# A change to a kernel

A Trainium2 kernel in raw Bass. Each change is traced through the code before it is run; then its result is given, and at the end why.

## The inputs

The reference program's inputs, by name, type and shape:

~~~text
x: float32 [1, 128, 256]
ctx_1024: float32 [1, 12544, 256]
mask_SxS2_ik0: int32 [128, 12544]
mask_BxSxS2_ff0: float32 [1, 128, 12544]
L0_xattn_W: float32 [256, 512]
L0_xattn_b: float32 [256]
L0_attn_ln_g: float32 [256]
L0_attn_ln_b: float32 [256]
L0_attn_W_qkv: float32 [256, 768]
L0_attn_b_qkv: float32 [768]
L0_attn_W_gate: float32 [256, 256]
L0_attn_b_gate: float32 [256]
L0_attn_W_proj: float32 [256, 256]
L0_attn_b_proj: float32 [256]
L0_ffn_Wg: float32 [8, 256]
L0_ffn_W1: float32 [8, 704, 256]
L0_ffn_W2: float32 [8, 704, 256]
L0_ffn_W3: float32 [8, 256, 704]
L1_xattn_w_sim: float32 [768]
L1_xattn_b_sim: float32 [1]
L1_xattn_W_qv: float32 [1024, 256]
L1_xattn_b_qv: float32 [256]
L1_attn_Wk: float32 [256, 256]
L1_attn_Wq: float32 [256, 256]
L1_attn_Wv: float32 [256, 256]
L1_attn_Wu: float32 [256, 256]
L1_attn_kln_w: float32 [16]
L1_attn_kln_b: float32 [16]
L1_attn_qln_w: float32 [16]
L1_attn_qln_b: float32 [16]
L1_ffn_ln_gamma: float32 [256]
L1_ffn_ln_beta: float32 [256]
L1_ffn_fc1_q: int32 [256, 1024]
L1_ffn_fc1_scales: float32 [2, 1024]
L1_ffn_fc1_bias: float32 [1024]
L1_ffn_fc2_q: int32 [1024, 256]
L1_ffn_fc2_scales: float32 [8, 256]
L1_ffn_fc2_bias: float32 [256]
L2_xattn_Wq: float32 [256, 256]
L2_xattn_bq: float32 [256]
L2_xattn_Wk: float32 [256, 256]
L2_xattn_bk: float32 [256]
L2_xattn_Wv: float32 [256, 256]
L2_xattn_bv: float32 [256]
L2_xattn_Wo: float32 [256, 256]
L2_xattn_bo: float32 [256]
L2_attn_Wq: float32 [256, 256]
L2_attn_Wk: float32 [256, 256]
L2_attn_Wv: float32 [256, 256]
L2_attn_Wo: float32 [256, 256]
L2_ffn_gate_w: float32 [8, 256]
L2_ffn_expert_bias: float32 [8]
L2_ffn_w_up: float32 [8, 1024, 256]
L2_ffn_w_down: float32 [8, 256, 1024]
L3_xattn_Wq: float32 [256, 256]
L3_xattn_Wk: float32 [256, 256]
L3_xattn_Wv: float32 [256, 256]
L3_xattn_Wo: float32 [256, 256]
L3_attn_q: float32 [256]
L3_attn_k: float32 [256]
L3_attn_log_decay: float32 [16]
L3_attn_norm_weight: float32 [256]
L3_attn_o_w: float32 [256, 256]
L3_ffn_gate_w: float32 [8, 256]
L3_ffn_wi_gate: float32 [8, 1024, 256]
L3_ffn_wi_up: float32 [8, 1024, 256]
L3_ffn_wo: float32 [8, 256, 1024]
~~~

## The kernel

This version passes the check below. Parts that the changes do not touch are left out, as marked.

~~~python
from contextlib import ExitStack
import numpy as np
import concourse.bass as bass
import concourse.mybir as mybir
F32 = mybir.dt.float32
F32R = mybir.dt.float32r
I32 = mybir.dt.int32
ALU = mybir.AluOpType
ACT = mybir.ActivationFunctionType
X = mybir.AxisListType.X
P = 128
D = 256
# ... lines 13 to 24 left out
BANK = 512
E = 8
# ... lines 27 to 31 left out
LAYERS = ["L0x", "L0a", "L0f", "L1x", "L1a", "L1f", "L2x", "L2a", "L2f", "L3x", "L3a", "L3f"]
# ... lines 33 to 36 left out
PACKS = {
    "L0x": dict(w1=512, w2=512, b=256),
# ... lines 39 to 41 left out
    "L1a": dict(qkv=1536, proj=512, ln_w=512, ln_b=512),
    "L1f": dict(ln_g=256, ln_b=256, b1=1024, b2=256),
    "L2x": dict(wq=512, wk=512, wv=512, proj=512, bq=256, bk=2, bv=256, b_out=256),
# ... lines 45 to 52 left out
NORM2 = {"dve": ["var2", "x2", "x2T"], "pool": ["rstd2"], "pe": ["x2T_ps"], "act": []}
TAIL = {"dve": ["o", "oT"], "pool": [], "pe": ["oT_ps", "out"], "act": []}
def stage_lists(layers):
    lists = {e: [] for e in ("pe", "dve", "act", "pool")}
    def add(layer, **stages):
        for e, names in stages.items():
            lists[e] += [f"{layer}.{n}" for n in names]
    for layer in layers:
# ... lines 61 to 70 left out
                dve=["neg", "qk", "qblk", *[f"AT{b}" for b in range(4)]], act=["elu"])
            add(layer, **TAIL)
        elif layer == "L1a":
            add(layer, pe=["qkv_ps", "qkT_ps", *[f"{n}{b}" for n in ("S", "turned") for b in range(4)], "num_ps"],
# ... lines 75 to 80 stand in the diff
        elif layer == "L1x":
            add(layer, dve=["A", "AT", "max", "gmax", "bat", "f", "fT"], pe=["AT_ps", "hc_ps", "fT_ps", "out"],
# ... lines 83 to 89 stand in the diff
                add(layer, dve=["abs", "onep", "ln", "decays"], act=["e", "ln1p", "decay"])
            add(layer, **TAIL)
        elif layer == "L0f":
            add(layer, pe=["logit"], dve=["weights"])
# ... lines 94 to 98 left out
        add(layer, dve=["end"])
# ... lines 100 to 109 left out
KEPT = {"L2x": [0 if c == 1 else 7 if c == WHOLE else 2 for c in range(7)], "L3x": [0] * 7}
KEY_STEPS = [(hf, nb) for hf in range(KD) for nb in range(KEY_UNITS)]
VALUE_STEPS = {"L2x": {0: 2, 2: 3, 3: 4, 4: 5, 6: 6}, "L3x": {j: j for j in range(VALUE_UNITS)}}
# ... lines 113 to 146 left out
HELD = [(c, b) for c in range(NC) for b in range(KEPT["L2x"][c])]
# ... lines 148 to 153 left out
def build(nc, a, layers=LAYERS):
    ctx = ExitStack()
    with ctx:
# ... lines 157 to 160 left out
        S4 = ctx.enter_context(nc.psum_tensor("S4", [P, 4, BANK], F32))
        T2 = ctx.enter_context(nc.psum_tensor("T2", [P, 2, BANK], F32))
        O2 = ctx.enter_context(nc.psum_tensor("O2", [P, 2, BANK], F32))
        S4f = S4[:, :, :].rearrange("p b n -> p (b n)")
        x = sb("x", [P, D])
        xn = sb("xn", [P, D])
        x2 = sb("x2", [P, D])
        xT = sb("xT", [P, KD, P])
        x2T = sb("x2T", [P, KD, P])
# ... lines 170 to 185 left out
        fb = wide[:, 0:2 * 3 * KD * 1024].rearrange("p (b n) -> p b n", b=2)
# ... lines 187 to 213 left out
        hid = arena[:, 0:1024]
        hidT = arena[:, 1024:2048].rearrange("p (t n) -> p t n", t=E)
# ... lines 216 to 227 left out
        yacc = arena[:, 4224:4480]
# ... lines 229 to 234 left out
        def pk(layer, name, k=None):
            at = 0
            for n, w in PACKS[layer].items():
                if n == name:
                    break
                at += w
            piece = packs[LAYERS.index(layer) % 2][:, at:at + w]
            return piece.rearrange("p (k n) -> p k n", k=k) if k else piece
# ... lines 243 to 255 left out
        rank, both = take(8), take(16)
# ... lines 257 to 266 left out
        def done(e, ins, name):
            assert STAGES[e][counted[e]] == name, (e, name, STAGES[e][counted[e]])
            counted[e] += 1
            ins.then_inc(stages[e], 1)
        def need(eng, e, name):
            eng.wait_ge(stages[e], STAGES[e].index(name) + 1)
# ... lines 273 to 278 left out
        def packed(eng, layer):
            eng.wait_ge(pack_in[LAYERS.index(layer) % 2], 16 * (layers.index(layer) // 2 + 1))
        L = {}
        def sems(layer, *names):
            L[layer] = {n: sem(f"{layer}_{n}") for n in names}
        for layer in layers:
# ... lines 285 to 296 left out
            elif layer == "L1f":
                sems(layer, "q_in")
# ... lines 299 to 313 left out
        def _(sp):
# ... lines 315 to 350 left out
            def load_quantised(layer):
                for b in range(2):
                    sp.dma_start(fb[:, b, 0:2048].bitcast(I32), a[f"fc{b + 1}_q"]).then_inc(L[layer]["q_in"], 16)
                    sp.dma_start(fb[:, b, 2048:4096], a[f"fc{b + 1}_scales"]).then_inc(L[layer]["q_in"], 16)
            def load_early(of):
# ... lines 356 to 358 left out
                if of == "L3x":
                    sp.wait_ge(L["L2x"]["s_taken"], 4 * PAIRS)
                    load_early_weights(of, s["early_in"])
            for i, layer in enumerate(layers):
# ... lines 363 to 500 left out
                if i + 1 < len(layers) and layers[i + 1] != "L3f" and (layers[i + 1] in FF or layers[i + 1] == "L1f"):
# ... lines 502 to 504 left out
                if i + 2 < len(layers) and layers[i + 1] not in ("L1x", "L2x", "L3x") and layers[i + 2] != "L3f":
# ... lines 506 to 510 left out
        def _(pool):
            def power(layer, stage, of, t, out):
                need(pool, "dve", f"{layer}.{of}")
                done("pool", nc.gpsimd.tensor_tensor(out, t, minus_half[:, 0:t.shape[1]], ALU.pow), f"{layer}.{stage}")
            nc.gpsimd.memset(minus_half[:, :], -0.5).then_inc(filled, 1)
            pool.wait_ge(filled, 1)
            for layer in layers:
                power(layer, "rstd", "var", mv[:, 1:2], rstd)
                if layer in ("L0a", "L1f"):
# ... lines 520 to 529 left out
        def _(pe):
            mm = nc.tensor.matmul
            def transposes(out, src, n, w=P):
                for t in range(n):
                    last = nc.tensor.transpose(out[0:w, t * P:(t + 1) * P], src[:, t * w:(t + 1) * w], ident)
                return last
            def product(out, lhsT, rhs, n=KD):
                for k in range(n):
                    last = mm(out, lhsT[:, k, :], rhs[:, k, :], start=(k == 0), stop=(k == n - 1))
                return last
            def warm(bank, n):
                for _ in range(n):
                    mm(bank[:, 0:P], ident, ident, start=True, stop=True)
            def early(of, b, bank, free=0):
                s = L[of]
                if b == 0:
                    pe.wait_ge(s["early_in"], 48 if of == "L3x" else 32)
                if free:
                    pe.wait_ge(s["early_taken"], free)
                for t in (2 * b, 2 * b + 1):
                    half, at = divmod(t, TB // 2)
                    for k in range(KD):
                        last = mm(bank[:, (t % 2) * D:(t % 2 + 1) * D], ctx_in[:, half, k, at * P:(at + 1) * P],
                                  early_wv[:, k, :], start=(k == 0), stop=(k == KD - 1))
                last.then_inc(s["early_ready"], 1)
            def after(n, bank, free=0):
# ... lines 556 to 562 left out
                for t in (2 * b, 2 * b + 1):
                    part, at = divmod(t, TB // 2)
                    for k in range(KD):
                        last = mm(bank[:, (t % 2) * D:(t % 2 + 1) * D], chunk[:, part, k, at * P:(at + 1) * P],
                                  early_wv[:, k, :], start=(k == 0), stop=(k == KD - 1))
                last.then_inc(s["after_ready"], 1)
            def norm(layer):
                if layer == "L3a":
                    return
                if layer == "L0a":
                    after(0, S4[:, 2])
                    warm(T2[:, 0], 3)
                elif layer == "L2a":
                    early("L3x", 1, O2[:, 1])
                    warm(T2[:, 0], 3)
# ... lines 578 to 583 stand in the diff
                done("pe", transposes(T2[:, 0], xn, KD), f"{layer}.xnT")
            def norm2(layer):
# ... lines 586 to 591 stand in the diff
                done("pe", transposes(T2[:, 1], x2, KD), f"{layer}.x2T_ps")
            def tail(layer, wait):
                if layer == "L2x":
                    early("L3x", 0, S4[:, 0])
                elif layer == "L2a":
                    early("L3x", 5, O2[:, 0])
                else:
                    warm(S4[:, 0], wait)
                if layer == "L2a":
                    pe.wait_ge(L["L3x"]["early_taken"], 5)
                need(pe, "dve", f"{layer}.o")
                done("pe", transposes(T2[:, 1], x2, KD), f"{layer}.oT_ps")
                need(pe, "dve", f"{layer}.oT")
                if layer == "L2a":
                    pe.wait_ge(L["L3x"]["early_taken"], 6)
                done("pe", product(O2[:, 0, 0:D], oT, pk(layer, "proj", KD)), f"{layer}.out")
            def qkv(layer, src, wait):
                w = pk(layer, "qkv", KD)
                if layer == "L2a":
                    pe.wait_ge(L["L3x"]["early_taken"], 1)
                product(S4[:, 0], src, w[:, :, 0:2 * D])
                done("pe", product(S4[:, 1, 0:D], src, w[:, :, 2 * D:3 * D]), f"{layer}.qkv_ps")
# ... lines 614 to 617 left out
                if layer == "L1a":
                    for b, bank in enumerate((T2[:, 1], O2[:, 0], O2[:, 1], T2[:, 1])):
                        early("L2x", b, bank, max(b - 2, 0))
                elif layer == "L2a":
                    early("L3x", 2, T2[:, 1])
                warm(S4[:, 2], wait)
                need(pe, "dve", f"{layer}.qk")
                done("pe", transposes(T2[:, 0], work, 2 * KD), f"{layer}.qkT_ps")
            def heads_products(layer, stage):
                for b in range(4):
                    done("pe", mm(S4[:, b], halfT[:, b // 2, :], blk[:, 4 * b:4 * b + 4, :], start=True, stop=True),
                         f"{layer}.{stage}{b}")
            def cross(layer):
                s = L[layer]
                plan = PLANS[layer]
                wq, wk, wv = (pk(layer, n, KD) for n in ("wq", "wk", "wv"))
# ... lines 634 to 637 left out
                def key_unit(c, hf, nb):
# ... lines 639 to 641 left out
                    for k in range(KD):
                        last = mm(ring(plan, u)[:, 0:HC // 2], wk[:, k, hf * P:(hf + 1) * P],
# ... lines 644 to 646 left out
                def value_unit(c, b):
# ... lines 648 to 650 left out
                    for t in (2 * b, 2 * b + 1):
                        half, at = divmod(t, TB // 2)
                        for k in range(KD):
                            last = mm(ring(plan, u)[:, (t % 2) * D:(t % 2 + 1) * D], ctx_in[:, half, k, at * P:(at + 1) * P],
                                      wv[:, k, :], start=(k == 0), stop=(k == KD - 1))
                    last.then_inc(s["t_ready"], 1)
                def scores(m, half):
# ... lines 658 to 662 left out
                    for n0, n1 in ((0, BANK), (BANK, HC)):
                        for i in range(2):
                            own = slice(HR * i, HR * (i + 1))
                            last = mm(S4f[:, i * 2 * BANK + n0:i * 2 * BANK + n1], q4[own, j, :],
# ... lines 667 to 680 left out
                def multiply(m):
                    c, j = divmod(m, NP)
                    if j == 0:
                        if c == EARLY:
                            pe.wait_ge(s["early_taken"], VALUE_UNITS)
# ... lines 686 to 741 left out
            def dispatched(layer):
# ... lines 743 to 765 left out
                def turn(p):
                    pe.wait_ge(s["h_ready"], p + 1)
                    for j in range(2):
                        transposes(T2[:, j], hid[:, j * BANK:(j + 1) * BANK], 4).then_inc(s["t_ready"], 1)
# ... lines 770 to 798 left out
            def experts(layer):
# ... lines 800 to 812 left out
                def expert(e, b, n, first=False):
# ... lines 814 to 822 left out
                    for j in range(2):
                        for t, rows in tiles(layer)[4 * j:4 * j + 4]:
                            last = nc.tensor.transpose(T2[0:rows, j, t % 4 * P:(t % 4 + 1) * P],
                                                       hid[:, t * P:t * P + rows], ident)
# ... lines 827 to 834 left out
            for layer in layers:
                norm(layer)
                packed(pe, layer)
                if layer == "L0x":
                    need(pe, "dve", f"{layer}.xT")
                    for k in range(KD):
                        mm(O2[:, 0, 0:D], xT[:, k, :], pk(layer, "w1", KD)[:, k, :], start=(k == 0), stop=False)
# ... lines 842 to 845 left out
                    for u, (c, b) in enumerate(PASSING):
# ... lines 847 to 850 left out
                        for t in (2 * b, 2 * b + 1):
                            for k in range(KD):
                                last = mm(S4[:, u % 4, (t % 2) * D:(t % 2 + 1) * D], first[:, k, t * P:(t + 1) * P],
                                          early_wv[:, k, :], start=(k == 0), stop=(k == KD - 1))
                        last.then_inc(s["held_ready"], 1)
                    warm(T2[:, 1], 3)
                    need(pe, "dve", f"{layer}.mean")
                    for k in range(KD):
                        last = mm(O2[:, 0, 0:D], x2T[:, k, :], pk(layer, "w2", KD)[:, k, :], start=False,
                                  stop=(k == KD - 1))
                    done("pe", last, f"{layer}.out")
                elif layer == "L0a":
                    norm2(layer)
                    need(pe, "dve", f"{layer}.xT")
                    done("pe", product(O2[:, 0, 0:D], xT, pk(layer, "gate", KD)), f"{layer}.gate_ps")
                    need(pe, "dve", f"{layer}.x2T")
                    qkv(layer, x2T, 1)
                elif layer in ("L1a", "L2a"):
                    need(pe, "dve", f"{layer}.xT")
                    qkv(layer, xT, 2)
                if layer in ("L0a", "L2a"):
                    if layer == "L2a":
                        early("L3x", 3, O2[:, 1], 2)
                        early("L3x", 4, T2[:, 1], 3)
                    else:
                        pe.wait_ge(L["L0x"]["after_taken"], len(AFTER))
                        warm(O2[:, 1], 11)
                    need(pe, "dve", f"{layer}.qblk")
                    heads_products(layer, "A")
                    if layer == "L2a":
                        pe.wait_ge(L["L3x"]["early_taken"], 4)
                    for b in range(4):
                        need(pe, "dve", f"{layer}.AT{b}")
                        for h in range(4 * b, 4 * b + 4):
                            last = mm(O2[:, 1, h * (DH + 1):(h + 1) * (DH + 1)], mats3[:, h, :], vaug[:, h, :],
# ... lines 886 to 888 left out
                elif layer == "L1a":
                    pe.wait_ge(L["L2x"]["early_taken"], 4)
                    warm(O2[:, 1], 11)
                    need(pe, "dve", f"{layer}.kblk")
                    heads_products(layer, "S")
                    warm(T2[:, 1], 4)
                    for b in range(4):
                        need(pe, "act", f"{layer}.p{b}")
                        done("pe", transposes(S4[:, b], mats[:, b * BANK:(b + 1) * BANK], 4), f"{layer}.turned{b}")
                        if b:
                            need(pe, "act", f"{layer}.pT{b - 1}")
                            for h in range(4 * b - 4, 4 * b):
                                last = mm(O2[:, 1, h * DH:(h + 1) * DH], matsT3[:, h, :], vaug[:, h, 0:DH],
                                          start=True, stop=True)
                    need(pe, "act", f"{layer}.pT3")
                    for h in range(12, H):
                        last = mm(O2[:, 1, h * DH:(h + 1) * DH], matsT3[:, h, :], vaug[:, h, 0:DH],
# ... lines 906 to 908 left out
                elif layer == "L3a":
                    warm(S4[:, 0], 13)
                    need(pe, "dve", f"{layer}.V")
                    for h in range(H):
                        last = mm(O2[:, 1, h * DH:(h + 1) * DH], decays[:, h, :], vaug[:, h, 0:DH],
                                  start=True, stop=True)
                    done("pe", last, f"{layer}.num_ps")
                    tail(layer, 13)
# ... lines 917 to 940 stand in the diff
                    need(pe, "dve", f"{layer}.xT")
                    if layer == "L2f":
                        pe.wait_ge(L["L3x"]["early_taken"], VALUE_UNITS)
                    done("pe", product(O2[:, 0, 0:E], xT, pk(layer, "gate", KD)), f"{layer}.logit")
                    (dispatched if layer == "L3f" else experts)(layer)
                elif layer == "L1x":
                    s = L[layer]
                    warm(O2[:, 1], 9)
                    need(pe, "dve", f"{layer}.A")
                    done("pe", transposes(T2[:, 1], x2, KD), f"{layer}.AT_ps")
                    need(pe, "dve", f"{layer}.AT")
                    def sim(n, q, first=False):
# ... lines 953 to 955 left out
                        for n0, n1 in ((0, BANK), (BANK, HC)):
                            for k in range(KD):
                                last = mm(S4f[:, q % 2 * 2 * BANK + n0:q % 2 * 2 * BANK + n1], x2T[:, k, :],
# ... lines 959 to 975 left out
                    def multiply(n):
                        pe.wait_ge(s[f"nat_in{n % 4}"], 16 * (n // 4 + 1))
                        for t in range(TH):
                            if t in (0, 4):
                                pe.wait_ge(s["t_act" if t else "t_dve"], n + 1)
                            last = mm(O2[:, 0, 0:D], pT[:, 2 * (n % 2) + t // 4, t % 4 * P:(t % 4 + 1) * P],
# ... lines 982 to 984 left out
                    warm(T2[:, 1], 20)
                    turn(0)
                    for n in range(1, 2 * NC):
                        turn(n)
                        multiply(n - 1)
                        if n == 2:
                            need(pe, "dve", f"{layer}.bat")
                            done("pe", mm(O2[:, 1, 0:D + 1], sc[:, 2, 0:P], work[:, 512:512 + D + 1], start=True, stop=True),
                                 f"{layer}.hc_ps")
                    multiply(2 * NC - 1)
                    warm(T2[:, 0], 3)
                    need(pe, "dve", f"{layer}.f")
                    warm(T2[:, 0], 6)
# ... lines 998 to 1000 left out
                    warm(T2[:, 0], 3)
                    need(pe, "dve", f"{layer}.fT")
                    w = pk(layer, "w_qv", 8)
                    fT = arena[:, 1024:1024 + 768].rearrange("p (k n) -> p k n", k=6)
                    for k in range(8):
                        last = mm(O2[:, 1, 0:D], xT[:, k, :] if k < 2 else fT[:, k - 2, :], w[:, k, :],
# ... lines 1007 to 1009 left out
        def _(act):
            def cross(layer):
                s = L[layer]
                plan = PLANS[layer]
                bias = pk(layer, "bk") if layer == "L2x" else None
                def key_unit(c, hf, nb):
# ... lines 1016 to 1023 left out
                    if bias is None:
                        ins = nc.scalar.activation(dst, src, ACT.Copy)
# ... lines 1026 to 1028 left out
                def value_unit(c, b):
# ... lines 1030 to 1033 left out
                    nc.scalar.activation(vv[:, c % 2, 2 * b:2 * b + 2, :].rearrange("p t n -> p (t n)"), ring(plan, u),
                                         ACT.Copy).then_inc(s["t_act"], 1)
                def take_turned(m, g):
# ... lines 1037 to 1040 left out
                    nc.scalar.activation(pT2[:, g * BANK:(g + 1) * BANK], ring(plan, u), ACT.Copy).then_inc(s["t_act"], 1)
                def take_quad(quad):
# ... lines 1043 to 1045 left out
                    nc.scalar.activation(o_sb[:, :], O2[:, 1, :], ACT.Copy).then_inc(s["o_taken"], 1)
# ... lines 1047 to 1095 left out
            def dispatched(layer):
                s = L[layer]
                need(act, "pe", f"{layer}.tokens")
                done("act", nc.scalar.activation(tokensT[:, 1], T2[:, 1], ACT.Copy), f"{layer}.tokens")
                for p in range(E // 2):
                    act.wait_ge(s["g_ready"], 2 * p + 1)
                    nc.scalar.activation(gated.rearrange("p (i n) -> p i n", i=2), S4[:, 0:2], ACT.Silu) \
                        .then_inc(s["act_done"], 1)
                    if p == 0:
                        need(act, "pe", f"{layer}.back")
                        done("act", nc.scalar.activation(backT, T2[:, 0], ACT.Copy), f"{layer}.back")
                    act.wait_ge(s["t_ready"], 2 * p + 2)
                    nc.scalar.activation(hidT[:, 4:8, :].rearrange("p t n -> p (t n)"), T2[:, 1], ACT.Copy) \
                        .then_inc(s["t_act"], 1)
            def experts(layer):
# ... lines 1111 to 1113 left out
                fn = ACT.Silu if layer in GATED else ACT.Gelu
                def expert(e):
# ... lines 1116 to 1120 left out
                    last = nc.scalar.activation(hidT[:, 4:4 + len(full), :].rearrange("p t n -> p (t n)"),
                                                T2[:, 1, 0:len(full) * P], ACT.Copy)
                    for t, rows in tiles(layer)[4 + len(full):]:
                        last = nc.scalar.activation(hidT[0:rows, t, :], T2[0:rows, 1, t % 4 * P:(t % 4 + 1) * P],
                                                    ACT.Copy)
# ... lines 1126 to 1129 left out
            def take_early(of, b, bank):
                s = L[of]
                act.wait_ge(s["early_ready"], b + 1)
                nc.scalar.activation(vv[:, EARLY % 2, 2 * b:2 * b + 2, :].rearrange("p t n -> p (t n)"), bank,
                                     ACT.Copy).then_inc(s["early_taken"], 1)
            for layer in layers:
                if layer == "L0x":
# ... lines 1137 to 1139 left out
                    for c in range(NC):
                        act.wait_ge(s[f"second_in{c % 3}"], 16 * (c // 3 + 1))
                        half = bufs[c % 3].rearrange("p (h k n) -> p h k n", h=2, k=KD)[:, 1]
                        for k in range(KD):
                            nc.scalar.activation(half[:, k], half[:, k], ACT.Copy,
                                                 accum_out=parts4[:, c, 1, k:k + 1]).then_inc(s["second_summed"], 1)
                elif layer == "L0a":
                    def take_after(n, bank):
                        act.wait_ge(L["L0x"]["after_ready"], n + 1)
                        nc.scalar.activation(held(AFTER[n]), bank, ACT.Copy).then_inc(L["L0x"]["after_taken"], 1)
# ... lines 1150 to 1152 left out
                    done("act", nc.scalar.activation(x2[:, :], x2[:, :], ACT.Sigmoid, accum_out=row), f"{layer}.sig")
# ... lines 1154 to 1165 left out
                elif layer == "L1a":
                    for b, bank in enumerate((T2[:, 1], O2[:, 0], O2[:, 1])):
                        take_early("L2x", b, bank)
                    need(act, "dve", f"{layer}.var2")
                    done("act", nc.scalar.activation(head_b, head_a, ACT.Sqrt), f"{layer}.std2")
                    take_early("L2x", 3, T2[:, 1])
                    def soft(b):
                        need(act, "dve", f"{layer}.sm{b}")
                        piece = mats[:, b * BANK:(b + 1) * BANK]
                        done("act", nc.scalar.activation(piece, piece, ACT.Exp), f"{layer}.p{b}")
                    def take_turned(b):
                        need(act, "pe", f"{layer}.turned{b}")
                        done("act", nc.scalar.activation(matsT[:, b * BANK:(b + 1) * BANK], S4[:, b], ACT.Copy),
                             f"{layer}.pT{b}")
                    soft(0)
                    for b in range(1, 4):
                        soft(b)
# ... lines 1183 to 1192 stand in the diff
                    if layer == "L2f":
                        take_early("L3x", 6, T2[:, 1])
                    if layer != "L0f":
                        need(act, "dve", f"{layer}.logit")
                        done("act", nc.scalar.activation(prob, prob, ACT.Exp, accum_out=row), f"{layer}.prob")
                    (dispatched if layer == "L3f" else experts)(layer)
                elif layer == "L1x":
                    s = L[layer]
                    need(act, "dve", f"{layer}.max")
                    for n in range(2 * NC):
# ... lines 1203 to 1213 left out
                        nc.scalar.activation(pT[:, 2 * (n % 2) + 1, 0:(TH - 4) * P], T2[:, 1, 0:(TH - 4) * P], ACT.Copy) \
                            .then_inc(s["t_act"], 1)
        @block.vector
        def _(dve):
            V = nc.vector
            def link(ins):
                owned["dve"] += 1
                ins.then_inc(own["dve"], 1)
                dve.wait_ge(own["dve"], owned["dve"])
# ... lines 1223 to 1227 left out
            def variance(src, layer, stage):
                link(V.bn_stats(stats, src))
                link(V.bn_aggr(mv, stats))
                done("dve", V.tensor_scalar(mv[:, 1:2], mv[:, 1:2], 1e-5, None, ALU.add), f"{layer}.{stage}")
            def scaled(out, src):
                return V.tensor_scalar(out, src, mv[:, 0:1], rstd, ALU.subtract, ALU.mult)
# ... lines 1234 to 1242 left out
            def norm2(layer):
                packed(dve, layer)
                variance(xn[:, :], layer, "var2")
                need(dve, "pool", f"{layer}.rstd2")
                link(scaled(x2[:, :], xn[:, :]))
                link(V.tensor_tensor(x2[:, :], x2[:, :], pk(layer, "ln_g"), ALU.mult))
# ... lines 1249 to 1263 stand in the diff
                for k in range(KD):
                    last = V.tensor_tensor(blk[:, k * HH:(k + 1) * HH, :], bcast(psum[:, k * P:(k + 1) * P], HH, False),
                                           bcast(C["head"], P), ALU.mult)
                done("dve", last, stage)
# ... lines 1268 to 1271 left out
                link(V.tensor_tensor(eye_a, eye_a, C["before"], ALU.mult))
# ... lines 1273 to 1275 left out
            def softmax_gate(layer, bias):
# ... lines 1277 to 1282 left out
                done("dve", V.tensor_scalar(prob, prob, rec, None, ALU.subtract), f"{layer}.logit")
# ... lines 1284 to 1286 left out
            def dispatched(layer):
# ... lines 1288 to 1308 left out
                for p in range(E // 2):
                    dve.wait_ge(s["act_done"], p + 1)
                    dve.wait_ge(s["g_ready"], 2 * p + 2)
                    V.tensor_tensor(hid.rearrange("p (i n) -> p i n", i=2), S4[:, 2:4],
# ... lines 1313 to 1316 left out
                    V.tensor_copy(hidT[:, 0:4, :].rearrange("p t n -> p (t n)"), T2[:, 0]).then_inc(s["t_dve"], 1)
                take_slots(E // 2 - 1)
                dve.wait_ge(s["y_ready"], E // 2 + 1)
            def experts(layer):
# ... lines 1321 to 1323 left out
                def add_up(e, b):
                    dve.wait_ge(s["y_ready"], e + 1)
                    V.tensor_tensor(yacc, O2[:, b, 0:D], yacc, ALU.add).then_inc(s["y_taken"], 1)
                    dve.wait_ge(s["y_taken"], e + 1)
                def expert(e, b, first=False):
# ... lines 1329 to 1331 left out
                    if layer in GATED:
                        dve.wait_ge(s["g_ready"], per * e + per)
                        V.scalar_tensor_tensor(
                            hid[:, 0:F].rearrange("p (i n) -> p i n", i=2), S4[:, 2:4, 0:F // 2], wcur[:, b:b + 1],
                            gated[:, 0:F].rearrange("p (i n) -> p i n", i=2), ALU.mult, ALU.mult) \
                            .then_inc(s["h_ready"], 1)
                    else:
                        V.tensor_scalar(hid[:, 0:F], gated[:, 0:F], wcur[:, b:b + 1], None, ALU.mult) \
# ... lines 1340 to 1343 left out
                    V.tensor_copy(hidT[:, 0:4, :].rearrange("p t n -> p (t n)"), T2[:, 0]).then_inc(s["t_dve"], 1)
# ... lines 1345 to 1350 left out
            def cross(layer):
                s = L[layer]
                plan = PLANS[layer]
                packed(dve, layer)
# ... lines 1355 to 1365 left out
                def take_turned(m, g):
# ... lines 1367 to 1370 left out
                    V.tensor_copy(pT2[:, g * BANK:(g + 1) * BANK], ring(plan, u)).then_inc(s["t_dve"], 1)
# ... lines 1372 to 1414 left out
                def decay(j):
# ... lines 1416 to 1426 left out
                    elif j == 1:
                        need(dve, "act", f"{layer}.ln1p")
                        done("dve", V.tensor_tensor(lam, lam, head_b[:, 0:H], ALU.subtract), f"{layer}.ln")
# ... lines 1430 to 1436 left out
                rep4 = work[:, BANK:3 * BANK].rearrange("p (h d r) -> p h d r", r=4, d=DH)
                q_ps = O2[:, 1, 0:D]
                if layer == "L2x":
                    link(V.tensor_tensor(x2[:, :], q_ps, pk(layer, "bq"), ALU.add))
                    q_ps = x2[:, :]
# ... lines 1442 to 1447 left out
                qT = S4f[:, 0:NP * P]
# ... lines 1449 to 1459 left out
                for m in range(PAIRS):
# ... lines 1461 to 1474 left out
                    if j == NP - 2:
                        dve.wait_ge(s["s_taken"], 4 * (m + 2))
                        V.tensor_tensor(alpha, n_best[c % 2], n_best[1 - c % 2], ALU.subtract).then_inc(s["delta"], 1)
# ... lines 1478 to 1488 left out
                ins = V.tensor_tensor(x2[:, :].rearrange("p (h d) -> p h d", h=H),
                                      acc.rearrange("p (h d) -> p h d", h=H), bcast(l_sum, DH), ALU.mult)
                if layer == "L2x":
                    link(ins)
                    ins = V.tensor_tensor(x2[:, :], x2[:, :], pk(layer, "bv"), ALU.add)
# ... lines 1494 to 1497 left out
            for layer in layers:
                norm(layer)
                packed(dve, layer)
                x2h = x2[:, :].rearrange("p (h d) -> p h d", h=H)
                if layer == "L0x":
# ... lines 1503 to 1516 left out
                    dve.wait_ge(s["first_summed"], NC)
                    dve.wait_ge(s["second_summed"], KD * NC)
                    link(V.tensor_reduce(mean, parts4.rearrange("p c h k -> p k (c h)"), X, ALU.add))
# ... lines 1520 to 1527 stand in the diff
                    done("dve", V.tensor_tensor(x2[:, :], O2[:, 0, 0:D], pk(layer, "b_gate"), ALU.add), f"{layer}.g")
                    need(dve, "pe", f"{layer}.qkv_ps")
                    qk = work[:, 0:2 * D]
                    link(V.tensor_tensor(qk, S4[:, 0], pk(layer, "b_qkv")[:, 0:2 * D], ALU.add))
                    link(V.memset(vaug, 1.0))
                    V.tensor_tensor(vaug[:, :, 0:DH], S4[:, 1, 0:D].rearrange("p (h d) -> p h d", h=H),
                                    pk(layer, "b_qkv")[:, 2 * D:3 * D].rearrange("p (h d) -> p h d", h=H), ALU.add)
# ... lines 1535 to 1537 left out
                    link(V.tensor_scalar(x2[:, :], x2[:, :], rec, None, ALU.mult))
                    q3 = qk.rearrange("p (a n) -> p a n", a=2)
                    link(V.tensor_tensor(q3, q3, bcast(x2[:, :], 2, False), ALU.mult))
# ... lines 1541 to 1570 left out
                elif layer == "L1a":
                    qk, q3 = work[:, 0:2 * D], work[:, 0:2 * D].rearrange("p (h d) -> p h d", d=DH)
                    sq, s3 = work[:, 512:1024], work[:, 512:1024].rearrange("p (h d) -> p h d", d=DH)
                    for n in ("ln_w", "ln_b"):
                        link(V.tensor_scalar(pk(layer, n)[:, 0:D], pk(layer, n)[:, 0:D], DH ** -0.5, None, ALU.mult))
# ... lines 1576 to 1579 left out
                    link(V.tensor_tensor(q3, qk_ps, bcast(vsum, DH), ALU.subtract))
# ... lines 1581 to 1591 left out
                    link(V.tensor_tensor(qk, qk, pk(layer, "ln_w"), ALU.mult))
                    done("dve", V.tensor_tensor(qk, qk, pk(layer, "ln_b"), ALU.add), f"{layer}.qk")
# ... lines 1594 to 1596 left out
                    for b in range(4):
# ... lines 1598 to 1601 left out
                        link(V.tensor_reduce(of, four, X, ALU.max))
                        done("dve", V.tensor_tensor(four, four, bcast(of, P), ALU.subtract), f"{layer}.sm{b}")
                    for b in range(4):
                        need(dve, "act", f"{layer}.p{b}")
# ... lines 1606 to 1611 stand in the diff
                    tail(layer)
                elif layer == "L3a":
                    done("dve", V.tensor_tensor(vaug[:, :, 0:DH], xn[:, :].rearrange("p (h d) -> p h d", h=H),
                                                bcast(vsum[:, 0:H], DH), ALU.mult), f"{layer}.V")
                    need(dve, "pe", f"{layer}.num_ps")
                    link(V.tensor_copy(x2[:, :], O2[:, 1, 0:D]))
                    link(V.tensor_tensor(work[:, 0:D], x2[:, :], x2[:, :], ALU.mult))
                    link(V.tensor_reduce(rec, work[:, 0:D], X, ALU.add))
                    done("dve", V.tensor_scalar(mv[:, 1:2], rec, 1.0 / D, 1e-6, ALU.mult, ALU.add), f"{layer}.var2")
                    need(dve, "pool", f"{layer}.rstd2")
                    link(V.tensor_scalar(x2[:, :], x2[:, :], rstd, None, ALU.mult))
                    done("dve", V.tensor_tensor(x2[:, :], x2[:, :], pk(layer, "norm"), ALU.mult), f"{layer}.o")
# ... lines 1624 to 1643 stand in the diff
                    cross(layer)
                elif layer in FF:
                    V.memset(yacc, 0.0)
                    if layer == "L0f":
# ... lines 1648 to 1652 left out
                    elif layer == "L2f":
                        softmax_gate(layer, pk(layer, "bias"))
# ... lines 1655 to 1661 left out
                    else:
# ... lines 1663 to 1666 left out
                        done("dve", V.tensor_tensor(wts, one0, one1, ALU.add), f"{layer}.onehot")
                        need(dve, "dve", f"{layer}.onehot")
                        link(V.tensor_tensor(wts, wts, prob, ALU.mult))
                        link(V.tensor_reduce(row, wts, X, ALU.add))
# ... lines 1671 to 1677 stand in the diff
                    if layer == "L2f":
                        variance(yacc, layer, "var3")
# ... lines 1680 to 1686 stand in the diff
                    link(V.tensor_tensor(x2[:, :], xn[:, :], w[:, 0:D], ALU.mult))
                    link(V.tensor_reduce(row, x2[:, :], X, ALU.add))
                    link(V.tensor_tensor(row, row, pk(layer, "b_sim"), ALU.add))
                    link(V.tensor_tensor(x2[:, :], xn[:, :], w[:, 2 * D:3 * D], ALU.mult))
                    done("dve", V.tensor_tensor(x2[:, :], x2[:, :], w[:, D:2 * D], ALU.add), f"{layer}.A")
                    need(dve, "pe", f"{layer}.AT_ps")
                    done("dve", V.tensor_copy(x2T[:, :, :].rearrange("p k n -> p (k n)"), T2[:, 1, 0:D]), f"{layer}.AT")
                    dve.wait_ge(L["L0x"]["held_out"], 32)
                    with dve.Fori(0, NC) as c:
                        for i in range(2):
                            dve.wait_ge(s["s_ready"], 2 * c + (i + 1))
                            V.tensor_scalar(arena[:, bass.ds(c * CH + i * HC, HC)],
                                            S4f[:, i * 2 * BANK:i * 2 * BANK + HC], row, None, ALU.add, ALU.max,
# ... lines 1700 to 1724 left out
                    link(V.reciprocal(rec, rec))
                    dve.wait_ge(s["pv_ready"], 2 * NC)
                    link(V.tensor_scalar(f[0], O2[:, 0, 0:D], rec, None, ALU.mult))
# ... lines 1728 to 1735 stand in the diff
def rows(*vs):
    return [np.broadcast_to(np.reshape(v, (1, -1)), (P, np.size(v))) for v in vs]
def pack(*parts):
# ... lines 1739 to 1789 left out
    for layer, names in ups.items():
# ... lines 1791 to 1809 left out
~~~

## The check

Each version is built for the chip and then run in the instruction-level simulator with its race detector on. The run must end, and the outputs must be finite and agree with the reference within bounds. A version can fail by a data race, a semaphore race, a deadlock, NaN or inf, wrong values, a read of memory that it has not written, or a refusal by the build. The simulator fills memory that was never written with NaN and refuses most reads of bytes that still belong to an earlier tile.

## Change 1, to the kernel above

~~~diff
--- before.py
+++ after.py
@@ -75,6 +75,7 @@
                 dve=["var2", "qk", "kblk", *[f"sm{b}" for b in range(4)]],
                 act=["std2", "p0", "p1", "pT0", "p2", "pT1", "p3", "pT2", "pT3"])
             add(layer, **TAIL)
+            add(layer, dve=["w"])
         elif layer == "L3a":
             add(layer, pe=["num_ps"], dve=["V", "var2"], pool=["rstd2"])
             add(layer, **TAIL)
@@ -83,7 +84,8 @@
                 pool=["gmax"], act=["bat"])
         elif layer == "L1f":
             add(layer, **NORM2)
-            add(layer, pe=["z_ps", "yT_ps", "out"], dve=["w", "z", "yT"], act=["y"])
+            add(layer, pe=["z_ps0", "z_ps1", "yT_ps0", "yT_ps1", "out"], dve=["z0", "z1", "yT0"],
+                act=["y0", "y1", "yT1"])
         elif layer in ("L2x", "L3x"):
             add(layer, pe=["q_ps", "qT_ps"], dve=["q", "q4"])
             if layer == "L3x":
@@ -578,6 +580,9 @@
                 elif layer == "L2f":
                     early("L3x", 6, T2[:, 1])
                     warm(T2[:, 0], 3)
+                elif layer == "L1f":
+                    early("L2x", 4, T2[:, 1])
+                    warm(T2[:, 0], 3)
                 elif layer != layers[0]:
                     warm(T2[:, 0], 11)
                 need(pe, "dve", f"{layer}.xn")
@@ -586,6 +591,10 @@
                 if layer == "L0a":
                     after(1, S4[:, 3])
                     warm(T2[:, 1], 5)
+                elif layer == "L1f":
+                    early("L2x", 5, O2[:, 1])
+                    early("L2x", 6, S4[:, 3])
+                    pe.wait_ge(L["L2x"]["early_taken"], 5)
                 else:
                     warm(T2[:, 1], 13)
                 need(pe, "dve", f"{layer}.x2")
@@ -917,24 +926,21 @@
                 elif layer == "L1f":
                     norm2(layer)
                     need(pe, "dve", f"{layer}.x2T")
-                    for b, bank in ((4, T2[:, 0]), (5, T2[:, 1]), (6, O2[:, 1])):
-                        early("L2x", b, bank)
-                    warm(S4[:, 3], 8)
-                    need(pe, "dve", f"{layer}.w")
+                    need(pe, "dve", "L1a.w")
                     w1 = fb[:, 0, 0:2048].rearrange("p (k n) -> p k n", k=KD)
                     w2 = fb[:, 1, 0:2048].rearrange("p (t n) -> p t n", t=8)
                     for i in range(2):
-                        last = product(S4[:, i], x2T, w1[:, :, i * BANK:(i + 1) * BANK])
-                    done("pe", last, f"{layer}.z_ps")
+                        done("pe", product(S4[:, i], x2T, w1[:, :, i * BANK:(i + 1) * BANK]), f"{layer}.z_ps{i}")
                     pe.wait_ge(L["L2x"]["early_taken"], VALUE_UNITS)
-                    warm(T2[:, 0], 9)
-                    need(pe, "act", f"{layer}.y")
                     for i in range(2):
-                        last = transposes(S4[:, 2 + i], hid[:, i * BANK:(i + 1) * BANK], 4)
-                    done("pe", last, f"{layer}.yT_ps")
-                    warm(T2[:, 0], 3)
-                    need(pe, "dve", f"{layer}.yT")
-                    done("pe", product(O2[:, 0, 0:D], hidT, w2, 8), f"{layer}.out")
+                        warm(T2[:, 0], 8 * i)
+                        need(pe, "act", f"{layer}.y{i}")
+                        done("pe", transposes(S4[:, 2 + i], hid[:, i * BANK:(i + 1) * BANK], 4), f"{layer}.yT_ps{i}")
+                    for t in range(8):
+                        if t % 4 == 0:
+                            need(pe, "act" if t else "dve", f"{layer}.yT{t // 4}")
+                        last = mm(O2[:, 0, 0:D], hidT[:, t, :], w2[:, t, :], start=(t == 0), stop=(t == 7))
+                    done("pe", last, f"{layer}.out")
                 elif layer in ("L2x", "L3x"):
                     cross(layer)
                 elif layer in FF:
@@ -1183,10 +1189,15 @@
                         take_turned(b - 1)
                     take_turned(3)
                 elif layer == "L1f":
-                    for b, bank in ((4, T2[:, 0]), (5, T2[:, 1]), (6, O2[:, 1])):
+                    for b, bank in ((4, T2[:, 1]), (5, O2[:, 1]), (6, S4[:, 3])):
                         take_early("L2x", b, bank)
-                    need(act, "dve", f"{layer}.z")
-                    done("act", nc.scalar.activation(hid, hid, ACT.Silu), f"{layer}.y")
+                    for i in range(2):
+                        half_hid = hid[:, i * BANK:(i + 1) * BANK]
+                        need(act, "dve", f"{layer}.z{i}")
+                        done("act", nc.scalar.activation(half_hid, half_hid, ACT.Silu), f"{layer}.y{i}")
+                    need(act, "pe", f"{layer}.yT_ps1")
+                    done("act", nc.scalar.activation(hidT[:, 4:8, :].rearrange("p t n -> p (t n)"), S4[:, 3], ACT.Copy),
+                         f"{layer}.yT1")
                 elif layer in ("L2x", "L3x"):
                     cross(layer)
                 elif layer in FF:
@@ -1249,15 +1260,22 @@
                 done("dve", V.tensor_tensor(x2[:, :], x2[:, :], pk(layer, "ln_b"), ALU.add), f"{layer}.x2")
                 need(dve, "pe", f"{layer}.x2T_ps")
                 done("dve", V.tensor_copy(x2T[:, :, :].rearrange("p k n -> p (k n)"), T2[:, 1, 0:D]), f"{layer}.x2T")
+            def unpack_weights(b):
+                return link(V.scalar_tensor_tensor(fb[:, b, 0:2048], fb[:, b, 0:2048].bitcast(I32), 128.0,
+                                                   fb[:, b, 2048:4096], ALU.subtract, ALU.mult))
             def tail(layer):
                 need(dve, "pe", f"{layer}.oT_ps")
                 done("dve", V.tensor_copy(oT.rearrange("p k n -> p (k n)"), T2[:, 1, 0:D]), f"{layer}.oT")
-                need(dve, "pe", f"{layer}.out")
-                residual(layer, O2[:, 0, 0:D])
-            def residual(layer, out):
+                if layer == "L1a":
+                    done("dve", V.scalar_tensor_tensor(fb[:, 1, 0:2048], fb[:, 1, 0:2048].bitcast(I32), 128.0,
+                                                       fb[:, 1, 2048:4096], ALU.subtract, ALU.mult), f"{layer}.w")
+                residual(layer, "out", O2[:, 0, 0:D])
+            def residual(layer, stage, out):
                 if "b_out" in PACKS[layer] or "b" in PACKS[layer]:
                     link(V.tensor_tensor(x[:, :], x[:, :], pk(layer, "b_out" if "b_out" in PACKS[layer] else "b"),
                                          ALU.add))
+                if stage:
+                    need(dve, "pe", f"{layer}.{stage}")
                 done("dve", V.tensor_tensor(x[:, :], out, x[:, :], ALU.add), f"{layer}.end")
                 need(dve, "dve", f"{layer}.end")
             def spread(psum, stage):
@@ -1520,8 +1538,8 @@
                     link(V.tensor_scalar(mean, mean, 1.0 / NK, None, ALU.mult))
                     done("dve", V.tensor_copy(x2T[:, :, :], bcast(mean, P)), f"{layer}.mean")
                     take_held(NC - 1)
-                    need(dve, "pe", f"{layer}.out")
-                    residual(layer, O2[:, 0, 0:D])
+                    packed(dve, layer)
+                    residual(layer, "out", O2[:, 0, 0:D])
                 elif layer == "L0a":
                     norm2(layer)
                     need(dve, "pe", f"{layer}.gate_ps")
@@ -1606,6 +1624,8 @@
                         last = V.tensor_reduce(head_b[:, 4 * b:4 * b + 4], mats3[:, 4 * b:4 * b + 4], X, ALU.add)
                     link(last)
                     link(V.reciprocal(head_b[:, 0:H], head_b[:, 0:H]))
+                    dve.wait_ge(L["L1f"]["q_in"], 64)
+                    unpack_weights(0)
                     need(dve, "pe", f"{layer}.num_ps")
                     done("dve", V.tensor_tensor(x2h, O2[:, 1, 0:D].rearrange("p (h d) -> p h d", h=H),
                                                 bcast(head_b[:, 0:H], DH), ALU.mult), f"{layer}.o")
@@ -1624,20 +1644,16 @@
                     tail(layer)
                 elif layer == "L1f":
                     norm2(layer)
-                    dve.wait_ge(L[layer]["q_in"], 64)
-                    for b in range(2):
-                        link(V.tensor_scalar(fb[:, b, 0:2048], fb[:, b, 0:2048].bitcast(I32), 128.0, None, ALU.subtract))
-                    link(V.tensor_tensor(fb[:, 0, 0:2048], fb[:, 0, 0:2048], fb[:, 0, 2048:4096], ALU.mult))
-                    done("dve", V.tensor_tensor(fb[:, 1, 0:2048], fb[:, 1, 0:2048], fb[:, 1, 2048:4096], ALU.mult),
-                         f"{layer}.w")
-                    need(dve, "pe", f"{layer}.z_ps")
-                    done("dve", V.tensor_tensor(hid, S4f[:, 0:1024], pk(layer, "b1"), ALU.add), f"{layer}.z")
-                    need(dve, "pe", f"{layer}.yT_ps")
-                    done("dve", V.tensor_copy(hidT.rearrange("p t n -> p (t n)"), S4f[:, 1024:2048]), f"{layer}.yT")
+                    for i in range(2):
+                        need(dve, "pe", f"{layer}.z_ps{i}")
+                        done("dve", V.tensor_tensor(hid[:, i * BANK:(i + 1) * BANK], S4[:, i],
+                                                    pk(layer, "b1")[:, i * BANK:(i + 1) * BANK], ALU.add), f"{layer}.z{i}")
+                    need(dve, "pe", f"{layer}.yT_ps0")
+                    done("dve", V.tensor_copy(hidT[:, 0:4, :].rearrange("p t n -> p (t n)"), S4[:, 2]), f"{layer}.yT0")
                     link(V.tensor_tensor(x[:, :], x[:, :], xn[:, :], ALU.add))
+                    link(V.scalar_tensor_tensor(x[:, :], pk(layer, "b2"), 0.5, x[:, :], ALU.mult, ALU.add))
                     need(dve, "pe", f"{layer}.out")
-                    link(V.tensor_tensor(x2[:, :], O2[:, 0, 0:D], pk(layer, "b2"), ALU.add))
-                    done("dve", V.scalar_tensor_tensor(x[:, :], x2[:, :], 0.5, x[:, :], ALU.mult, ALU.add),
+                    done("dve", V.scalar_tensor_tensor(x[:, :], O2[:, 0, 0:D], 0.5, x[:, :], ALU.mult, ALU.add),
                          f"{layer}.end")
                     need(dve, "dve", f"{layer}.end")
                 elif layer in ("L2x", "L3x"):
@@ -1671,7 +1687,7 @@
                         link(V.reciprocal(row, row))
                         link(V.tensor_scalar(prob, prob, row, None, ALU.mult))
                         dispatched(layer)
-                        residual(layer, O2[:, 1, 0:D])
+                        residual(layer, None, O2[:, 1, 0:D])
                         continue
                     need(dve, "dve", f"{layer}.weights")
                     experts(layer)
@@ -1680,7 +1696,7 @@
                         link(V.tensor_tensor(x[:, :], x[:, :], xn[:, :], ALU.add))
                         need(dve, "pool", f"{layer}.rstd3")
                         link(scaled(yacc, yacc))
-                    residual(layer, yacc)
+                    residual(layer, None, yacc)
                 elif layer == "L1x":
                     s = L[layer]
                     w = pk(layer, "w_sim")
@@ -1728,8 +1744,7 @@
                     done("dve", V.tensor_tensor(f[1], xn[:, :], f[0], ALU.mult), f"{layer}.f")
                     need(dve, "pe", f"{layer}.fT_ps")
                     done("dve", V.tensor_copy(arena[:, 1024:1024 + 768], S4f[:, 0:768]), f"{layer}.fT")
-                    need(dve, "pe", f"{layer}.out")
-                    residual(layer, O2[:, 1, 0:D])
+                    residual(layer, "out", O2[:, 1, 0:D])
 def blocks(w):
     k = w.shape[0] // P
     return w.reshape(k, P, w.shape[1]).transpose(1, 0, 2).reshape(P, k * w.shape[1])
~~~

### Trace

1. Hunks in order.
 - Stage lists: `L1a` gains DVE stage `w` after `TAIL`; `L1f` gets `z_ps0/1`, `yT_ps0/1`, `z0/z1`, `yT0`, `y0/y1`, `yT1`.
 - PE `norm`: for L1f, early unit 4 goes to `T2[:, 1]`, then three warms on `T2[:, 0]`.
 - PE `norm2`: unit 5 goes to `O2[:, 1]`, unit 6 to `S4[:, 3]`, then a wait for `early_taken` 5.
 - PE L1f body: waits for `L1a.w`, halves of z, halves of the transposes, a product loop over 8 tiles.
 - ACT L1f: takes from the new banks, Silu by halves, copies `S4[:, 3]` to `hidT[:, 4:8]`.
 - DVE: `unpack_weights`, `tail`, `residual(layer, stage, out)`.
 - DVE L0x: an added `packed`, new `residual` call.
 - DVE L1a: wait for `q_in` 64, `unpack_weights(0)`.
 - DVE L1f: halves, and `b2` folded into `x` early.
 - Other `residual` calls: L3f, other FF layers, L1x.

2. Stage order, since `done` asserts it. L1a on DVE emits `o`, then in `tail` `oT`, `w`, then `end` in `residual`. The list has `TAIL` (`o`, `oT`), `w`, then `end` from the common `add(layer, dve=["end"])`. L1f on PE emits `x2T_ps`, `z_ps0`, `z_ps1`, `yT_ps0`, `yT_ps1`, `out`; ACT emits `y0`, `y1`, `yT1`; DVE emits `z0`, `z1`, `yT0`, `end`. All match. Whether a left-out line still names `L1f.w` or `L1f.yT` is not visible.

3. Unit 4 in `T2[:, 1]`: is the bank free? Its last writer in L1a is `transposes(T2[:, 1], x2, KD)` for `oT_ps`, read by the DVE copy `oT`. PE passed `need(pe, "dve", f"{layer}.oT")` before L1a's `out`, so the read is complete. `early` skips its load wait because `b` is 4; PE passed that wait at unit 0 in L1a. ACT reads after `early_ready` 5. PE's next write of `T2[:, 1]` is the `x2T_ps` transposes, behind `pe.wait_ge(L["L2x"]["early_taken"], 5)`. Closed by that wait.

4. Unit 5 in `O2[:, 1]`: L1a's `num_ps` was read by the DVE instruction that ends in `done` of `o`, and PE needed `o` in `tail`. Unit 6 in `S4[:, 3]`: the last user is `turned3`, read by ACT as `pT3`; PE waited with `need(pe, "act", f"{layer}.pT3")`. The later write there is `yT_ps1`, after the wait for `early_taken` of `VALUE_UNITS`. `range(VALUE_UNITS)` and units 0 to 6 elsewhere agree with 7. While ACT still reads `O2[:, 1]` or `S4[:, 3]`, PE writes `T2[:, 1]`, `S4[:, 0]` and `S4[:, 1]`: other banks, so the bank × quadrant collision that the Trainium skill's PSUM page describes does not arise.

5. Could these waits form a cycle? ACT enters L1f after `take_turned(3)`, and each `take_early` needs only `early_ready` 5, 6, 7. PE issues unit 4 before needing `xn`, and units 5 and 6 before waiting for 5 taken. ACT's first DVE wait, for `z0`, comes after all three takes. No cycle. `early_taken` is incremented only by ACT, whose queue is strict FIFO per the Trainium skill's tensor engine page, so its thresholds 5 and 7 are unambiguous.

6. L1f halves with numbers. i=0: z into `S4[:, 0]` columns 0..511; DVE adds `b1[0:512]` into `hid[0:512]`. i=1: `S4[:, 1]`, `hid[512:1024]`. DVE reading bank 0 while PE writes bank 1 touches different banks. ACT runs Silu on each half in place after its `z{i}`. PE transposes half 0 into `S4[:, 2]` after `y0`, half 1 into `S4[:, 3]` after `y1`. DVE copies bank 2 into `hidT[:, 0:4]`; ACT copies bank 3 into `hidT[:, 4:8]`. Disjoint bytes and disjoint banks.

7. The product: t=0 needs DVE `yT0`, t=4 needs ACT `yT1`; t=0 has start, t=7 has stop. Tile t of `w2` meets tile t of `hidT`: half 0 fills 0..3, half 1 fills 4..7. `O2[:, 0]` was read by L1a's `end`; PE needed `L1f.x2`, which is later on DVE. `warm(T2[:, 0], 8 * i)` gives 0 then 8 matmuls; `T2[:, 0]` held `xnT`, and `x2`, then `x2T`, lie later in DVE's stages. Closed.

8. Weights. Is the arithmetic the same? `(q - 128.0) * scales`, in place from the int32 view, in both `fb[:, 0]` and `fb[:, 1]`; formerly a subtract then a multiply. Each is one instruction with two SBUF inputs at the same start partition. Each output element replaces its own input element. The first is linked, so its completion precedes the later DVE `done` of `L1a.w`; the second carries the increment itself. PE waits for `L1a.w` before either product. Writers and readers are ordered.

9. Does `q_in` reach 64 while DVE is in L1a? `load_quantised` issues two DMAs for each of two halves, 4 × 16 = 64, and full completion is awaited, as the Trainium skill's DMA page demands. The call is made from the SP loop at `layers[i + 1] == "L1f"`, thus during i = L1a. The lines that hold its guard are left out. A guard on L1a's `o` or `end` would make a cycle, because DVE now waits for `q_in` before `o`; a guard on an earlier layer, or on PE's L1a work up to `num_ps`, would not. Nothing printed shows such a cycle, so this stays a residual risk. Likewise nothing printed shows L1a using `fb`'s bytes while the loaded data sits there.

10. `residual`: the bias is now added to `x` before the wait for `out`. Does PE or ACT still read `x`? None of PE's visible products or transposes reads `x`; `x` belongs to DVE. The add is linked before the final add. L1a's pack is `qkv`, `proj`, `ln_w`, `ln_b`, so it takes no bias. L0x has `b`; its pack is awaited at the loop top and again by the new line. The FF calls pass `None`: `yacc` is finished on DVE in `experts`, and `dispatched` awaits `y_ready` of `E // 2 + 1`. L1x and `tail` pass `"out"`. Every visible call has the three arguments.

11. L1f sum: x + xn, then `b2 * 0.5 + x`, then `O2 * 0.5 + x`, equal to x + xn + 0.5 (out + b2). Both earlier steps are linked, and the last one takes a single PSUM input, as the Trainium skill's PSUM page requires of VectorE.

12. Leaving L1f: `S4[:, 2]` and `S4[:, 3]` were read before `out`, and `O2[:, 1]` was taken before the transposes, so L2x finds these banks idle.

13. Weighing: no certain fault on any printed path. The riskiest new access is unit 6 in `S4[:, 3]`, later overwritten by `yT_ps1`; the wait for `early_taken` of `VALUE_UNITS` closes it. The remaining doubt is the hidden guard of the quantised load, which would show as a deadlock. The forecast is that the version passes.

Verdict before the run: it passes the check (chance of passing: 87 in 100).

### Result

The version passed the check. It also gave the right result on a Trainium2 chip.

## Why change 1 passed

A near version failed with a data race:

~~~text
PsumBankConflict: PSUM bank conflict (core 0): Activation READ(T2) and the earlier PE WRITE(T2) both use PSUM bank 4, partitions 0-31, and nothing orders them: the earlier instruction is PE instruction #741 and engine Activation is only synchronized with PE instructions through #736.
Prior Instruction I-1652 :  PE Matmult out=[dt.float32@T2_set+128:[[1024, 128], [1, 128]]] in=[dt.float32@consts_set:[[650, 128], [1, 128]], dt.float32@xn_set+128:[[256, 128], [1, 128]]] start_tensor_calc=True stop_tensor_calc=True is_transpose=True tile_size=(128, 128) tile_position=(0, 0)  update:S[pe_stages]++1
[cut]
~~~

From that version to this one:

~~~diff
--- before.py
+++ after.py
@@ -1190,5 +1190,5 @@
                     take_turned(3)
                 elif layer == "L1f":
-                    for b, bank in ((4, T2[:, 0]), (5, T2[:, 1]), (6, O2[:, 1])):
+                    for b, bank in ((4, T2[:, 1]), (5, O2[:, 1]), (6, S4[:, 3])):
                         take_early("L2x", b, bank)
                     for i in range(2):
~~~

The easiest place to break is the agreement between two separate bank lists, one on PE and one on ACT. PE now puts early unit 4 of L2x in `T2[:, 1]` (`early("L2x", 4, T2[:, 1])`), unit 5 in `O2[:, 1]` and unit 6 in `S4[:, 3]`. ACT drains them by `((4, T2[:, 1]), (5, O2[:, 1]), (6, S4[:, 3]))`, the same pairs.

The near version kept ACT's old list, so after `early_ready` 5 ACT read `T2[:, 0]`. PE meanwhile went on to `warm(T2[:, 0], 3)` and to the two transposes of `xn` into that bank. The message fits: the prior write reads `xn`, goes to T2 and updates `pe_stages`. ACT is ordered only through #736, likely unit 4's last matmul; three warms and two transposes make #741. With the right list ACT reads `T2[:, 1]`. PE next writes that bank for `x2T_ps`, behind `pe.wait_ge(L["L2x"]["early_taken"], 5)`, and `S4[:, 3]` behind the wait for `VALUE_UNITS`.

The rule, from the message and the Trainium skill's PSUM page: a TensorE write and a ScalarE read of one bank and quadrant must be ordered. The old list would also have fetched units 5 and 6 from banks where PE had not put them; that consequence was not run.

The trace in hindsight. Steps 3 and 4 decided it: they follow units 4, 5 and 6 to their banks and to the waits that guard them. The trace never sets ACT's bank list beside PE's, which is the place the near version broke. Step 13 ranks `S4[:, 3]` as riskiest, while the near version failed on `T2[:, 0]`.

Step 9 rests on left-out lines: the guard is not printed, and neither is the call to `load_quantised`; only the condition `layers[i + 1] == "L1f"` is. The pass shows that the load, now awaited in L1a, makes no cycle, and no race with L1a's use of those bytes was reported. It also settles step 2's doubt about left-out lines that might still name `L1f.w` or `L1f.yT`.

To carry over. When a change moves PSUM results to other banks, pair the producer's bank with the consumer's bank unit by unit. Then find the wait that holds the producer's next write to each bank until that read is done.
